# A change to a kernel

A Trainium2 kernel in raw Bass. Each change is traced through the code before it is run; then its result is given, and at the end why.

## The inputs

From the reference program:

~~~python
kernel_name = 'mk_macaron_d1_jaxref_r8_33ad34'
_drawn_inputs = setup_inputs
def setup_inputs(seed: int=0):
    np.random.seed(seed)
    _w = jnp.asarray
    def _L0_attn_setup():
        import jax, jax.numpy as jnp
        import numpy as np
        D_MODEL = 256
        NUM_HEADS = 16
        HEAD_DIM = D_MODEL // NUM_HEADS
        SCALE = HEAD_DIM ** (-0.5)
        ALPHA = 1.0
        key = jax.random.key(seed)
        ks = jax.random.split(key, 9)
        B, T = (2, 256)
        s = 0.02
        w = lambda k: jax.random.normal(k, (D_MODEL, D_MODEL), jnp.float32) * s
        b = lambda k: jax.random.normal(k, (D_MODEL,), jnp.float32) * s
        return {'x': jax.random.normal(ks[0], (B, T, D_MODEL), jnp.float32), 'q_w': w(ks[1]), 'q_b': b(ks[2]), 'k_w': w(ks[3]), 'k_b': b(ks[4]), 'v_w': w(ks[5]), 'v_b': b(ks[6]), 'o_w': w(ks[7]), 'o_b': b(ks[8])}
    _L0_attn_in = _L0_attn_setup()
    def _L0_ffn_setup():
        import jax, jax.numpy as jnp
        import numpy as np
        TOPK = 2
        NORM_TOPK = True
        SCALE = 1.0
        EPS = 1e-09
        key = jax.random.key(seed)
        ks = jax.random.split(key, 9)
        h, i, E = (256, 128, 16)
        std = 0.02
        return {'x': jax.random.normal(ks[0], (1, 256, h), jnp.float32), 'Wr': jax.random.normal(ks[1], (E, h), jnp.float32) * std, 'bias': jnp.zeros((E,), jnp.float32), 'Wg': jax.random.normal(ks[2], (E, h, i), jnp.float32) * std, 'Wu': jax.random.normal(ks[3], (E, h, i), jnp.float32) * std, 'Wd': jax.random.normal(ks[4], (E, i, h), jnp.float32) * std, 'sWg': jax.random.normal(ks[5], (h, i), jnp.float32) * std, 'sWu': jax.random.normal(ks[6], (h, i), jnp.float32) * std, 'sWd': jax.random.normal(ks[7], (i, h), jnp.float32) * std}
    _L0_ffn_in = _L0_ffn_setup()
    _d = {'L0_attn_x': _L0_attn_in['x'], 'L0_attn_q_w': _L0_attn_in['q_w'], 'L0_attn_q_b': _L0_attn_in['q_b'], 'L0_attn_k_w': _L0_attn_in['k_w'], 'L0_attn_k_b': _L0_attn_in['k_b'], 'L0_attn_v_w': _L0_attn_in['v_w'], 'L0_attn_v_b': _L0_attn_in['v_b'], 'L0_attn_o_w': _L0_attn_in['o_w'], 'L0_attn_o_b': _L0_attn_in['o_b'], 'L0_ffn_Wr': _L0_ffn_in['Wr'], 'L0_ffn_bias': _L0_ffn_in['bias'], 'L0_ffn_Wg': _L0_ffn_in['Wg'], 'L0_ffn_Wu': _L0_ffn_in['Wu'], 'L0_ffn_Wd': _L0_ffn_in['Wd'], 'L0_ffn_sWg': _L0_ffn_in['sWg'], 'L0_ffn_sWu': _L0_ffn_in['sWu'], 'L0_ffn_sWd': _L0_ffn_in['sWd']}
    _x0 = _d['L0_attn_x']
    _d['L0_attn_x'] = jax.random.normal(jax.random.fold_in(jax.random.key(seed), 1), (2, 512, 256), dtype=_x0.dtype)
    del _x0
    return _d
def setup_inputs(seed=0):
    import zlib
    import numpy as np
    out = dict(_drawn_inputs(seed))
    spreads = {'L0_ffn_bias': (0.0, 0.8)}
    factors = {'L0_attn_q_w': 8.0,
     'L0_attn_q_b': 64.0,
     'L0_attn_k_w': 8.0,
     'L0_attn_k_b': 22.548,
     'L0_attn_v_b': 8.0,
     'L0_attn_o_b': 2.954,
     'L0_ffn_Wr': 7.39,
     'L0_ffn_Wg': 6.784,
     'L0_ffn_Wu': 6.694,
     'L0_ffn_Wd': 6.69,
     'L0_ffn_sWg': 4.845,
     'L0_ffn_sWu': 4.753,
     'L0_ffn_sWd': 4.769}
    for name, (base, spread) in spreads.items():
        noise = np.random.default_rng([zlib.crc32(name.encode()), seed]).standard_normal(out[name].shape)
        drawn = base * np.exp(spread * noise) if base else spread * noise
        out[name] = jnp.asarray(drawn.astype(out[name].dtype))
    for name, factor in factors.items():
        out[name] = (out[name] * factor).astype(out[name].dtype)
    return out
~~~

## The kernel

This version passes the check below. Parts that the changes do not touch are left out, as marked.

~~~python
from contextlib import ExitStack
import concourse.bass as bass
from concourse import mybir
ALU = mybir.AluOpType
ACT = mybir.ActivationFunctionType
AX = mybir.AxisListType
F32 = mybir.dt.float32
F32R = mybir.dt.float32r
BF16 = mybir.dt.bfloat16
I32 = mybir.dt.int32
U32 = mybir.dt.uint32
P = 128
NEG = -3.0e38
def macaron_kernel(nc, x, q_w, k_w, v_w, o_w, qk_b, v_b, o_b, r_w, r_b, experts, masks, out):
    B, SEQ, D = x.shape
    E = experts.shape[0] - 1
    F = experts.shape[2] // 6
    N = B * SEQ
    NT = N // P
    KT = D // P
    NP_ = NT // 2
    H, HD = 16, 16
    QT = SEQ // P
    NB = (2 * N + E * (P - 1)) // P
    G = 4
    NG = B * H // G
    RING = 4
    XRING = 12
    PEEL = 5
    EPS_LN, EPS_TOP = 1e-5, 1e-9
    WE = KT * 2 * F + D
    GU = 2 * F
    XW = D + 1
    NOWHERE = 1 << 29
    STK = 6 * HD
    STM = STK + 2
    STD = STM + 6
    VW = HD + 1
    assert (P, KT, F, NB, QT) == (128, 2, 128, 31, 4)
    x_v = x.rearrange("b (t p) d -> p (b t) d", p=P)
    out_v = out.rearrange("b (t p) d -> p (b t) d", p=P)
    slots_x = nc.dram_tensor("slots_x", (NB * P, XW), F32, kind="Internal").ap()
    results = nc.dram_tensor("results", (2 * 2 * N, D), F32, kind="Internal").ap()
    parts_d = nc.dram_tensor("parts_d", (2, KT, B, 3, P, SEQ), BF16, kind="Internal").ap()
    with ExitStack() as ctx:
        def sb(name, shape, dt=F32, to=ctx):
            return to.enter_context(nc.sbuf_tensor(name, shape, dt))
        def sem(name):
            return ctx.enter_context(nc.semaphore(name))
        bank = [ctx.enter_context(nc.psum_tensor(f"bank{i}", [P, 512], F32)) for i in range(8)]
# ... lines 51 to 54 left out
        wl = sb("wl", [P, E + 1, WE], F32R)
        rw = [sb(f"rw_{i}", [P, KT, E], F32R) for i in "hl"]
        rw_s = sb("rw_s", [P, KT, E])
        res = sb("res", [P, NT, D])
        xn = sb("xn", [P, NT, XW])
        att = xn
        to_row = sb("to_row", [P, 4, NT], I32)
        ident = sb("ident", [P, P])
        ident_b = sb("ident_b", [P, P], BF16)
        ones_b = sb("ones_b", [P, P], BF16)
        below_b = sb("below_b", [P, P], BF16)
        stats = sb("stats", [P, NT, 6])
        mv = sb("mv", [P, NT, 2])
        rstd = sb("rstd", [P, NT])
        dev = sb("dev", [P, NT])
        warm = sb("warm", [P, 8])
        eps = sb("eps", [P, 1])
        dec = sb("dec", [P, SEQ])
        hide = sb("hide", [P, P], BF16)
        rows_k = sb("rows_k", [6, SEQ], BF16)
        rows_q = sb("rows_q", [8, SEQ], BF16)
        qkb = sb("qkb", [P, 2, KT])
        vb = sb("vb", [P, D])
        ob = sb("ob", [P, D])
        rb = sb("rb", [P, E])
        dn = sb("dn", [P, E])
        kk = sb("kk", [P, NT])
        lt = sb("lt", [P, E, E], BF16)
        bno = sb("bno", [1, NB])
        mx = sb("mx", [P, NT])
        rsum = sb("rsum", [P, NT])
        top = sb("top", [P, 2, NT])
        fst = sb("fst", [P, NT])
        gate = sb("gate", [P, 2, NT])
        nblk = sb("nblk", [P, E])
        base = sb("base", [P, E])
        incl = sb("incl", [1, E])
        bex = sb("bex", [1, NB])
        bexi = sb("bexi", [1, NB + 1], I32)
        slot = sb("slot", [P, 2, NT], U32)
        r1 = ExitStack()
        xnT = [sb(f"xnT_{i}", [P, KT, N], F32R, r1) for i in "hl"]
        r1.close()
        r1 = ExitStack()
        sb("below_wa", [P, 2 * KT * N], F32, r1)
        r0 = ExitStack()
        wa_raw = [sb(f"wa_raw{j}", [P, KT, D], F32, r0) for j in "qkv"]
        r0.close()
        wa_l = [sb(f"wa{j}_l", [P, KT, D], F32R, r1) for j in "qkv"]
        wa = [[sb(f"wa{j}_h", [P, KT, D], F32R, r1), wa_l[j]] for j in range(3)]
        r1.close()
        r6 = ExitStack()
        sb("below_zeros", [P, 2 * KT * N], F32, r6)
        zeros = sb("zeros", [P, 11, XW], F32, r6)
        r6.close()
        ct = [sb(f"ct{i}", [P, 1280]) for i in range(6)]
        r2 = ExitStack()
        r0 = ExitStack()
        place_k = sb("place_k", [6, SEQ], F32, r0)
        place_q = sb("place_q", [8, SEQ], F32, r0)
        r0.close()
# ... lines 116 to 124 left out
        ysb = [sb(f"ysb{i}", [P, D], F32, r2) for i in range(RING)]
        lgT = sb("lgT", [E, N], F32, r2)
        lg = sb("lg", [P, NT, E], F32, r2)
        pr = sb("pr", [P, NT, E], F32, r2)
        tmp = sb("tmp", [P, NT, E], F32, r2)
        oh = sb("oh", [P, 2, NT, E], F32, r2)
        ohs = sb("ohs", [P, NT, E], BF16, r2)
        big = sb("big", [P, NB * E], F32, r2)
        iota_i = sb("iota_i", [P, 512], I32, r2)
        r2.close()
# ... lines 135 to 165 left out
        V = sb("V", [P, NT, H * VW + 16], F32, r5)
# ... lines 167 to 169 left out
        s_small = sem("s_small")
        s_rws = sem("s_rws")
        s_const = sem("s_const")
        s_w = [sem(f"s_w{q}") for q in range(E + 1)]
        s_whi = sem("s_whi")
        s_wlo_v = sem("s_wlo_v")
        s_rw = sem("s_rw")
        s_zero = sem("s_zero")
        s_eps = sem("s_eps")
        s_rb = sem("s_rb")
        s_fill = sem("s_fill")
        s_dv = sem("s_dv")
        s_pool = sem("s_pool")
        s_mv = sem("s_mv")
        s_dev = sem("s_dev")
        s_xn = sem("s_xn")
        s_tr = sem("s_tr")
        s_thi = sem("s_thi")
        s_tlo = sem("s_tlo")
        s_rt = sem("s_rt")
        s_lt = sem("s_lt")
        s_lr = sem("s_lr")
        s_lg = sem("s_lg")
        s_ex = sem("s_ex")
        s_oh = sem("s_oh")
        s_cnt = sem("s_cnt")
        s_rk = sem("s_rk")
        s_slot = sem("s_slot")
        s_bex = sem("s_bex")
        s_sc = [sem(f"s_sc{i}") for i in range(4)]
        s_to = sem("s_to")
        s_xb = [sem(f"s_xb{i}") for i in range(XRING)]
        s_xt = sem("s_xt")
        s_xth = sem("s_xth")
        s_xtl = sem("s_xtl")
        s_gu = sem("s_gu")
        s_sg = sem("s_sg")
        s_hm = sem("s_hm")
        s_ht = sem("s_ht")
        s_hth = sem("s_hth")
        s_htl = sem("s_htl")
        s_y = sem("s_y")
        s_ysh = sem("s_ysh")
        s_ye = sem("s_ye")
        s_ys = [sem(f"s_ys{i}") for i in range(RING)]
        s_yg = [sem(f"s_yg{i}") for i in range(NT)]
        s_cm0 = sem("s_cm0")
        s_cmb = sem("s_cmb")
        s_was = [sem(f"s_was{i}") for i in range(3)]
# ... lines 219 to 256 left out
        EARLY = 8
        NJ = NT + NB
        t_tiles = [(0,), (3, 1), (2,)]
        ct_at = {0: 0, 3: 512, 1: 640, 2: 1024}
        LEAD = 6
# ... lines 262 to 264 left out
        NH = B * H
        def three(eng, to, xs, ws, ins):
            terms = [(k, a, b) for k in range(KT) for a, b in ((0, 0), (0, 1), (1, 0))] if ins is None else ins
            for i, (k, a, b) in enumerate(terms):
                mm = eng.matmul(to, xs(k, a), ws(k, b), start=i == 0, stop=i == len(terms) - 1)
            return mm
        turns = [(n, r) for n in (0, 1) for r in range(NT // 2)]
        turns += [(2, 0), (2, 1), (3, 0), (3, 1), (2, 2), (2, 3), (3, 2), (3, 3)]
        def number(n, r):
            return turns.index((n, r)) + 1
        def turn_bank(n, r):
            return bank[r % 2 + (2 if n == 3 and r < 2 else 0)]
        def turned(n, r, i):
            to, at = (xo, 2 * P * r) if n == 2 and r < 2 else (xnT, 2 * P * r)
            return to[i][:, :, at:at + 2 * P]
        def landed(f, b):
            r = b % XRING
            return s_xb[r], 16 * (f * ((NB - r + XRING - 1) // XRING) + b // XRING + 1)
        def scattered(f, b):
            r = b % RING
            return s_ys[r], 16 * (f * ((NB - r + RING - 1) // RING) + b // RING + 1)
        def over_blocks(step):
            for b in range(NB + 3):
                step(b, [0 <= b - k < NB for k in range(4)])
        block = ctx.enter_context(nc.Block())
        @block.sync
        def _(sp):
            def load_x(r):
                sp.dma_start(res[:, 2 * r:2 * r + 2, :], x_v[:, 2 * r:2 * r + 2, :]).then_inc(s_x[r], 16)
            def load_expert(q):
                sp.dma_start(w_raw[:, order[q], :], experts[order[q]]).then_inc(s_w[q], 16)
            for r in range(NP_):
                load_x(r)
            sp.dma_start(rw_s[:], r_w).then_inc(s_rws, 16)
            sp.dma_start(rb[:], r_b.partition_broadcast(P)).then_inc(s_rb, 16)
            load_expert(0)
            rows_of = slots_x.rearrange("(p a) d -> p a d", p=P)
            sp.wait_ge(s_zero, 2)
            for a, n in ((0, 11), (11, 10), (21, 10)):
                sp.dma_start(rows_of[:, a:a + n, :], zeros[:, 0:n, :]).then_inc(s_fill, 16)
            sp.dma_start(qkb[:], qk_b).then_inc(s_small, 16)
            sp.dma_start(vb[:], v_b.partition_broadcast(P)).then_inc(s_small, 16)
            sp.dma_start(ob[:], o_b.partition_broadcast(P)).then_inc(s_small, 16)
            at = SEQ + 1 + P
            sp.wait_ge(s_place, 2)
            for to in (place_k[0:3, :], place_q[5:8, :]):
                sp.dma_start(to[0:2, :], masks[0:2, at:at + SEQ]).then_inc(s_msk, 16)
                sp.dma_start(to[2:3, :], masks[6:7, at:at + SEQ]).then_inc(s_msk, 16)
            for q in range(1, EARLY + 3):
                load_expert(q)
            for q, (gate_sem, count) in zip(range(EARLY + 3, E + 1, 2), ((s_to, 2), (s_sc[0], 8 * NT), (s_to, 3))):
                sp.wait_ge(gate_sem, count)
                load_expert(q)
                load_expert(q + 1)
            def blocks(f):
                def load(b):
                    sp.dma_start(xb[b % XRING][:], slots_x[b * P:(b + 1) * P, :]).then_inc(s_xb[b % XRING], 16)
                for i in range(4):
                    sp.wait_ge(s_sc[i], 16 * NT // 2 * (f + 1))
                for b in range(XRING):
                    load(b)
                if f == 0:
                    for j, w in enumerate((q_w, k_w, v_w)):
                        sp.dma_start(wa_raw[j][:], w).then_inc(s_was[j], 16)
                    sp.dma_start(dec[:], masks[:, 0:SEQ]).then_inc(s_dcy, 16)
                for b in range(XRING, NB):
                    sp.wait_ge(s_xt, f * NB + b - XRING + 1)
                    sp.wait_ge(*scattered(f, b - XRING))
                    load(b)
            def load_results(f):
                for r in range(RING):
                    sp.wait_ge(s_ys[r], 16 * ((NB - r + RING - 1) // RING) * (f + 1))
                rows_v = results.rearrange("(f k t p) d -> f t p k d", f=2, k=2, p=P)
                for t in range(NT):
                    sp.dma_start(yg[t][:], rows_v[f, t]).then_inc(s_yg[t], 16)
            def attention():
                def store_parts(it):
                    sp.wait_ge(s_pl, it + 1)
                    c, m, op = it // 4, it // 2 % 2, it % 2
                    sp.dma_start(parts_d[op, m, c].rearrange("i p t -> p i t"), part[it % 5][:])\
                        .then_inc(s_pd[it], 16)
                def load_stacks(g):
# ... lines 347 to 353 left out
                    for op, stk in ((1, stk_k), (0, stk_q)):
                        row = 0
                        for a, n in ((0, 3), (1, 2), (2, 1)):
                            src = parts_d[op, hg // 2, c].rearrange("i (d h) t -> d i h t", d=HD)
                            src = src[:, :, hg % 2 * G:(hg % 2 + 1) * G, :].rearrange("d i h t -> d i (h t)")
                            src = src[:, a:a + 1, :].to_broadcast([HD, n, G * SEQ]) if op else src[:, 0:n, :]
                            dst = stk[g % 3][row:row + n * HD, :, :].rearrange("p h t -> p (h t)")
                            sp.dma_start(dst, src).then_inc(s_stk[g % 3], 16)
                            row += n * HD
                def decay_rows(i):
                    for to, own in ((stk_k[i][STM:STD, :, :], rows_k), (stk_q[i][STK:STD, :, :], rows_q)):
                        n = own.shape[0]
                        sp.dma_start(to, own[:, None, :].to_broadcast([n, G, SEQ])).then_inc(s_dec, 16)
                def store_maxima(g):
                    sp.wait_ge(s_mts, g + 1)
                    dst = stk_k[g % 3][STK:STM, :, :].rearrange("a u (i t) -> a (u i) t", t=P)
                    sp.dma_start(dst, mT[g % 2][:]).then_inc(s_mr[g % 2], 16)
# ... lines 371 to 398 left out
        def _(pool):
            steps = [0]
            def link(ins):
                steps[0] += 1
                ins.then_inc(s_pool, 1)
                pool.wait_ge(s_pool, steps[0])
# ... lines 405 to 426 left out
            pool.tensor_copy(ident_b[:], ident[:]).then_inc(s_const, 1)
            link(pool.iota(to_row[:], pattern=[[P, 4 * NT]], base=0, channel_multiplier=1))
            link(pool.memset(hide[:], 0.0))
            pool.affine_select(out=hide[:], in_=hide[:], compare_op=ALU.is_ge, fill=NEG, base=0,
                               pattern=[[1, P]], channel_multiplier=-1).then_inc(s_hide, 1)
            def scatter(f):
                for k in range(2):
                    for half in range(2):
# ... lines 435 to 442 left out
                        pool.wait_ge(s_slot, 2 * f + k + 1)
                        if f == 0 and k == 0 and half == 0:
                            pool.wait_ge(s_fill, 48)
                        for t in tiles:
                            where = bass.IndirectOffsetOnAxis(ap=slot[:, k, t:t + 1], axis=0)
                            pool.indirect_dma_start(slots_x, where, xn[:, t, :], None)\
                                .then_inc(s_sc[2 * k + half], 16)
            def scatter_results(f):
                def step(b, live):
                    if live[3]:
                        c = b - 3
                        pool.wait_ge(*landed(f, c))
                        pool.wait_ge(s_ye, f * NB + c + 1)
                        where = bass.IndirectOffsetOnAxis(ap=xb[c % XRING][:, D:XW].bitcast(U32), axis=0)
                        pool.indirect_dma_start(results, where, ysb[c % RING][:], None, bounds_check=4 * N - 1,
                                                oob_is_err=False).then_inc(s_ys[c % RING], 16)
                over_blocks(step)
            scatter(0)
            pool.wait_ge(s_small, 48)
            pool.tensor_scalar(qkb[:, 0, :], qkb[:, 0, :], HD ** -0.5, None, ALU.mult).then_inc(s_qkb, 1)
            scatter_results(0)
            for b in range(NB - RING, NB):
                pool.wait_ge(*scattered(0, b))
            pool.memset(V[:], 1.0).then_inc(s_vone, 1)
            for it in range(8):
                pool.wait_ge(s_pm, it + 1)
                pool.tensor_tensor(part[it % 5][:, 2, :], pq[it % 2][:], part[it % 5][:, 1, :], ALU.subtract)\
                    .then_inc(s_pl, 1)
            for t in range(NT):
                pool.tensor_tensor(res[:, t, :], res[:, t, :], ob[:], ALU.add).then_inc(s_resb, 1)
            for it in range(3, 8):
                pool.wait_ge(s_pd[it], 16)
# ... lines 475 to 477 left out
            link(pool.tensor_copy(wo[0][:], raw))
            pool.tensor_tensor(wo[1][:], raw, wo[0][:].bitcast(F32), ALU.subtract).then_inc(s_wo, 1)
            scatter(1)
            scatter_results(1)
        @block.scalar
        def _(act):
            loads = [0]
            def load_table(func):
                act.activation(warm[:, loads[0]:loads[0] + 1], eps[:], func)
                loads[0] += 1
            def split_high(q):
                act.wait_ge(s_w[q], 16)
                act.activation(wh[:, order[q], :], w_raw[:, order[q], :], ACT.Copy).then_inc(s_whi, 1)
            def deviation(n, r):
                act.wait_ge(s_mv, NP_ * n + r + 1)
                act.activation(dev[:, 2 * r:2 * r + 2], mv[:, 2 * r:2 * r + 2, 1], ACT.Sqrt, bias=eps[:])\
                    .then_inc(s_dev, 1)
            def turn_high(n, r):
                act.wait_ge(s_tr, number(n, r))
                src = turn_bank(n, r)[:].rearrange("p (k t) -> p k t", k=KT)
                act.activation(turned(n, r, 0), src, ACT.Copy).then_inc(s_thi, 1)
            def hidden(j, par, first):
                act.wait_ge(s_gu, j + 1)
                if not first:
                    act.wait_ge(s_hm, j - 1)
                act.activation(sg[par][:], bank[2 + par][:, 0:F], ACT.Silu).then_inc(s_sg, 1)
            def hidden_high(j, par, first):
                act.wait_ge(s_ht, j + 1)
                if not first:
                    act.wait_ge(s_y, j - 1)
                act.activation(hT[par][0][:], bank[4 + par][:, 0:P], ACT.Copy).then_inc(s_hth, 1)
            def logits_out(f, i):
                act.wait_ge(s_rt, 2 * f + i + 1)
                act.activation(lgT[:, i * 512:(i + 1) * 512], bank[4 + i][0:E, :], ACT.Copy).then_inc(s_lt, 1)
            def ffn(f):
                load_table(ACT.Exp)
                act.wait_ge(s_lg, f + 1)
                act.activation(pr[:], lg[:], ACT.Exp).then_inc(s_ex, 1)
                load_table(ACT.Silu)
                if f == 0:
                    for q in range(1, EARLY):
                        split_high(q)
                for i in range(NT + 2):
                    if i < NT:
                        hidden(f * NJ + i, (f * NJ + i) % 2, i < 2 and not f)
                    if 0 <= i - 1 < NT:
                        hidden_high(f * NJ + i - 1, (f * NJ + i - 1) % 2, i - 1 < 2 and not f)
                    if f == 0 and EARLY + i <= E:
                        split_high(EARLY + i)
                if f == 0:
                    act.wait_ge(s_msk, 64)
                    act.activation(rows_k[:], place_k[:], ACT.Copy).then_inc(s_row, 1)
                    act.activation(rows_q[:], place_q[:], ACT.Copy).then_inc(s_row, 1)
                def step(b, live):
                    j = f * NJ + NT + b
                    if live[0]:
                        act.wait_ge(s_xt, f * NB + b + 1)
                        if b < 2:
                            act.wait_ge(s_gu, j - 1)
                        act.activation(xT[b % 2][0][:], bank[b % 2][:, 0:D].rearrange("p (k t) -> p k t", k=KT),
                                       ACT.Copy).then_inc(s_xth, 1)
                    if live[1]:
                        hidden(j - 1, (j - 1) % 2, False)
                    if live[2]:
                        hidden_high(j - 2, j % 2, False)
                over_blocks(step)
                if f == 0:
                    for j in range(3):
                        act.wait_ge(s_was[j], 16)
                        act.activation(wa[j][0][:], wa_raw[j][:], ACT.Copy, scale=1.0 if j else HD ** -0.5)\
                            .then_inc(s_wah, 1)
            act.wait_ge(s_eps, 1)
            load_table(ACT.Sqrt)
            for r in range(NP_ + 2):
                if r < NP_:
                    deviation(0, r)
                if r == 2:
                    act.wait_ge(s_rws, 16)
                    act.activation(rw[0][:], rw_s[:], ACT.Copy).then_inc(s_rw, 1)
                if r >= 2:
                    turn_high(0, r - 2)
            split_high(0)
            logits_out(0, 0)
            logits_out(0, 1)
            ffn(0)
            def part_high(it):
                m, op = it // 2 % 2, it % 2
                act.wait_ge(s_qk, it + 1)
                if it >= 5:
                    act.wait_ge(s_pd[it - 5], 16)
                act.activation(part[it % 5][:, 0, :], bank[2 + it % 2][:], ACT.Identity, bias=qkb[:, op, m:m + 1])\
                    .then_inc(s_ph, 1)
            load_table(ACT.Sqrt)
# ... lines 571 to 575 left out
            def part_middle(it):
                act.wait_ge(s_pr, it + 1)
                act.activation(part[it % 5][:, 1, :], pq[it % 2][:], ACT.Copy).then_inc(s_pm, 1)
            part_high(0)
            part_high(1)
# ... lines 581 to 593 left out
            part_middle(7)
            load_table(ACT.Exp)
            def out_of_v(g):
                act.wait_ge(s_pv, g + 1)
                if g >= 2:
                    act.wait_ge(s_otr, g - 1)
                if g == 0:
                    for it in range(3, 8):
                        act.wait_ge(s_pd[it], 16)
                act.activation(osb[g % 2][:], bank[6][:], ACT.Copy).then_inc(s_ot, 1)
            for n in range(NH):
                for i, (a, b) in enumerate(((0, 512), (512, 1024), (1024, 1280))):
                    act.wait_ge(s_st, 3 * n + i + 1)
                    if n >= 6 and i == 0:
                        act.wait_ge(s_pv, (n - 6) // G + 1)
                    act.activation(ct[n % 6][:, a:b], bank[2 + i][:, 0:b - a], ACT.Exp).then_inc(s_exp, 1)
                if n % G == 2 and n > G:
                    out_of_v(n // G - 1)
# ... lines 612 to 627 left out
        def _(pe):
            def turn(n, r):
                if r >= 2 and n < 2:
                    pe.wait_ge(s_tlo, number(n, r - 2))
                for k in range(KT):
                    for t in range(2):
                        mm = pe.transpose(turn_bank(n, r)[:, (2 * k + t) * P:(2 * k + t + 1) * P],
                                          xn[:, 2 * r + t, k * P:(k + 1) * P], ident[:])
                mm.then_inc(s_tr, 1)
            def keep_busy(to, n):
                for _ in range(n):
                    pe.matmul(to[:], ident_b[:], below_b[:, None, :].to_broadcast([P, QT, P]), start=True, stop=True,
                              skip_group_check=True)
            def rows(t):
                return lambda k, a: xnT[a][:, k, t * P:(t + 1) * P]
            def gate_up(j, par, first, xs, ws):
                if not first:
                    pe.wait_ge(s_hm, j - 1)
                three(pe, bank[2 + par][:, 0:GU], xs, ws, None).then_inc(s_gu, 1)
            def hidden_turn(j, par, first):
                pe.wait_ge(s_hm, j + 1)
                if not first:
                    pe.wait_ge(s_htl, j - 1)
                pe.transpose(bank[4 + par][:, 0:P], hm[par][:], ident[:]).then_inc(s_ht, 1)
            def down(j, par, wd):
                pe.wait_ge(s_htl, j + 1)
                three(pe, bank[6 + par][:, 0:D], lambda k, a: hT[par][a][:], lambda k, b: wd(b),
                      [(0, 0, 0), (0, 0, 1), (0, 1, 0)]).then_inc(s_y, 1)
            def logits(n, r):
                pe.wait_ge(s_tlo, number(n, r))
                mm = three(pe, bank[4 + r // 2][0:E, r % 2 * 2 * P:(r % 2 + 1) * 2 * P],
                           lambda k, a: rw[a][:, k, :],
                           lambda k, b: xnT[b][:, k, 2 * r * P:2 * (r + 1) * P], None)
                if r % 2:
                    mm.then_inc(s_rt, 1)
            def logits_turn(f, i):
                pe.wait_ge(s_lt, 2 * f + i + 1)
                for t in range(4 * i, 4 * i + 4):
                    mm = pe.transpose(bank[6][:, t * E:(t + 1) * E], lgT[:, t * P:(t + 1) * P], ident[0:E, 0:E])
                mm.then_inc(s_lr, 1)
# ... lines 668 to 682 left out
                def w_s(k, b):
                    return (wh, wl)[b][:, E, k * GU:(k + 1) * GU]
# ... lines 685 to 745 left out
            def v_products(tiles):
                for t in tiles:
                    if t >= QT:
                        pe.wait_ge(s_v, t - QT + 1)
                    three(pe, bank[v_bank[t]][:, 0:D], rows(t), lambda k, b: wa[2][b][:, k, :], None)\
                        .then_inc(s_vp, 1)
            def qk_product(it):
                c, m, op = it // 4, it // 2 % 2, it % 2
                if it >= 2:
                    pe.wait_ge(s_pr, it - 1)
                three(pe, bank[2 + it % 2][:], lambda k, a: wa[op][a][:, k, m * P:(m + 1) * P],
                      lambda k, b: xnT[b][:, k, c * SEQ:(c + 1) * SEQ], None).then_inc(s_qk, 1)
            def score(n, i):
                g, u, num = n // G, n % G, QT * n + QT - 1 - i
                if n % G == 0 and i == QT - 1:
                    pe.wait_ge(s_stk[g % 3], 96 * (g // 3 + 1))
                if num >= 3:
                    pe.wait_ge(s_max, num - 2)
                pe.matmul(bank[s_bank[num % 3]][:, 0:(i + 1) * P], stk_k[g % 3][0:STK, u, i * P:(i + 1) * P],
                          stk_q[g % 3][0:STK, u, 0:(i + 1) * P], start=True, stop=True).then_inc(s_s, 1)
# ... lines 766 to 780 left out
            def maxima_turn(g):
                pe.wait_ge(s_nm, g + 1)
                if g >= 3:
                    pe.wait_ge(s_att, g - 2)
                pe.transpose(bank[7][:].bitcast(BF16)[0:2 * G * QT, 0:P], negm[g % 2][:].rearrange("p a n -> p (a n)"),
                             ident_b[:]).then_inc(s_mt, 1)
# ... lines 787 to 801 left out
            def out_turn(g):
                pe.wait_ge(s_ot, g + 1)
                pe.wait_ge(s_mts, min(g + 3, NG))
                if g >= 1:
                    pe.wait_ge(s_att, g)
                for i in range(QT):
                    mm = pe.transpose(bank[7][:, i * P:(i + 1) * P], osb[g % 2][:, i * P:(i + 1) * P], ident[:])
                mm.then_inc(s_otr, 1)
# ... lines 810 to 835 left out
            def project(t):
                if t >= 2:
                    pe.wait_ge(s_res2, t - 1)
                own = (lambda k, a: xo[a][:, k, t * P:(t + 1) * P]) if t < QT else rows(t)
                three(pe, bank[o_bank[t // QT][t % 2]][:, 0:D], own, lambda k, b: wo[b][:, k, :], None)\
                    .then_inc(s_o, 1)
            for n in range(G - LEAD, NH + G):
# ... lines 843 to 845 left out
                for i in range(QT):
                    if 0 <= ahead < NH:
                        score(ahead, QT - 1 - i)
                    if 0 <= n < NH and i:
                        scores_t(n, i - 1)
                    if i == 1 and ahead % G == 0 and G <= ahead <= NH:
                        maxima_turn(ahead // G - 1)
                    if n >= G:
                        for j in v_steps.get((n % G, i), ()):
                            times_v(n // G - 1, j)
                if n == NH + 3:
                    pe.wait_ge(s_xn, 2 * NP_ + 1)
                    turn(3, 0)
                if n % G == 3 and n > G:
                    out_turn(n // G - 1)
                if n == NH - LEAD:
# ... lines 862 to 880 left out
            for r in (0, 1):
                logits(3, r)
            pe.wait_ge(s_tlo, number(2, 3))
            for t in range(QT, NT):
# ... lines 885 to 890 left out
            for r in (2, 3):
                logits(3, r)
            logits_turn(1, 1)
            ffn(1)
        @block.vector
        def _(dve):
            steps = [0]
            def link(ins):
                steps[0] += 1
                ins.then_inc(s_dv, 1)
                dve.wait_ge(s_dv, steps[0])
            def split_low(q):
                e = order[q]
                dve.wait_ge(s_whi, q + 1)
                dve.tensor_tensor(wl[:, e, :], w_raw[:, e, :], wh[:, e, :].bitcast(F32), ALU.subtract)\
                    .then_inc(s_wlo_v, 1)
            def statistics(r):
                for t in (2 * r, 2 * r + 1):
                    ins = dve.bn_stats(stats[:, t, :], res[:, t, :])
                link(ins)
                for t in (2 * r, 2 * r + 1):
                    ins = dve.bn_aggr(mv[:, t, :], stats[:, t, :])
                ins.then_inc(s_mv, 1)
            def normal_rows(n, r):
                dve.wait_ge(s_dev, NP_ * n + r + 1)
                link(dve.reciprocal(rstd[:, 2 * r:2 * r + 2], dev[:, 2 * r:2 * r + 2]))
                for t in (2 * r, 2 * r + 1):
                    ins = dve.tensor_scalar(xn[:, t, 0:D], res[:, t, :], mv[:, t, 0:1], rstd[:, t:t + 1],
                                            ALU.subtract, ALU.mult)
                ins.then_inc(s_xn, 1)
            def turn_low(n, r):
                dve.wait_ge(s_thi, number(n, r))
                src = turn_bank(n, r)[:].rearrange("p (k t) -> p k t", k=KT)
                dve.tensor_tensor(turned(n, r, 1), src, turned(n, r, 0).bitcast(F32), ALU.subtract).then_inc(s_tlo, 1)
            def over_e(a):
                return a.unsqueeze(2).to_broadcast([P, NT, E])
            def over_t(a):
                return a[:, None, :].to_broadcast([P, NT, E])
            def route(f):
                dve.wait_ge(s_lr, 2 * f + 2)
                if f == 0:
                    dve.wait_ge(s_const, 2)
                    dve.wait_ge(s_rb, 16)
                tt, red = dve.tensor_tensor, dve.tensor_reduce
                link(tt(lg[:], bank[6][:, 0:NT * E].rearrange("p (t e) -> p t e", e=E), over_t(rb[:]), ALU.add))
                link(red(mx[:], lg[:], AX.X, ALU.max))
                tt(lg[:], lg[:], over_e(mx[:]), ALU.subtract).then_inc(s_lg, 1)
                dve.wait_ge(s_ex, f + 1)
                for k in range(2):
                    src = pr
                    if k:
                        link(dve.scalar_tensor_tensor(out=lg[:].rearrange("p t e -> p (t e)"),
                                                      in0=oh[:, 0].rearrange("p t e -> p (t e)"), scalar=-4.0,
                                                      in1=pr[:].rearrange("p t e -> p (t e)"), op0=ALU.mult,
                                                      op1=ALU.add))
                        src = lg
                    link(red(top[:, k, :], src[:], AX.X, ALU.max))
                    link(tt(tmp[:], src[:], over_e(top[:, k, :]), ALU.is_equal))
                    link(tt(tmp[:], tmp[:], over_t(dn[:]), ALU.mult))
                    link(red(fst[:], tmp[:], AX.X, ALU.max))
                    link(tt(oh[:, k], over_t(dn[:]), over_e(fst[:]), ALU.is_equal))
                tt(ohs[:], oh[:, 0], oh[:, 1], ALU.add).then_inc(s_oh, 1)
                link(red(mx[:], pr[:], AX.X, ALU.add))
                link(dve.reciprocal(rsum[:], mx[:]))
                dve.wait_ge(s_cnt, f + 1)
                cnt = big[:, 0:E * NT].rearrange("p (e k) -> p e k", k=NT)
                link(tt(cnt, bank[4][:, 0:E].unsqueeze(2).to_broadcast([P, E, NT]),
                        kk[:, None, :].to_broadcast([P, E, NT]), ALU.is_gt))
                link(red(nblk[:], cnt, AX.X, ALU.add))
                before = big[:, 0:E * E].rearrange("p (e g) -> p e g", g=E)
                link(tt(before, nblk[:, None, :].to_broadcast([P, E, E]), lt[:], ALU.mult))
                link(red(base[:], before, AX.X, ALU.add))
                dve.wait_ge(s_rk, f + 1)
                link(tt(tmp[:], bank[3][:, 0:NT * E].rearrange("p (t e) -> p t e", e=E), over_t(base[:]), ALU.add))
                for k in range(2):
                    link(tt(oh[:, k], oh[:, k], tmp[:], ALU.mult))
                    with nc.allow_low_precision(reason="sums of whole numbers, exact in float32"):
                        red(slot[:, k], oh[:, k], AX.X, ALU.add).then_inc(s_slot, 1)
                link(tt(incl[0:1, 0:E - 1], base[0:1, 1:E], base[0:1, 1:E], ALU.max))
                ends = big[0:1, 0:NB * (E - 1)].rearrange("p (b e) -> p b e", e=E - 1)
                link(tt(ends, incl[:, None, 0:E - 1].to_broadcast([1, NB, E - 1]),
                        bno[:].unsqueeze(2).to_broadcast([1, NB, E - 1]), ALU.is_le))
                with nc.allow_low_precision(reason="sums of whole numbers, exact in float32"):
                    link(red(bex[:], ends, AX.X, ALU.add))
                dve.tensor_scalar(bexi[:, 0:NB], bex[:], float(WE), None, ALU.mult).then_inc(s_bex, 1)
                link(tt(top[:], top[:], rsum[:, None, :].to_broadcast([P, 2, NT]), ALU.mult))
                link(tt(fst[:], top[:, 0, :], top[:, 1, :], ALU.add))
                link(dve.tensor_scalar(fst[:], fst[:], EPS_TOP, None, ALU.add))
                link(dve.reciprocal(rsum[:], fst[:]))
                link(dve.scalar_tensor_tensor(out=gate[:], in0=top[:], scalar=0.5,
                                              in1=rsum[:, None, :].to_broadcast([P, 2, NT]),
                                              op0=ALU.mult, op1=ALU.mult))
            def times_up(j, par, first):
                dve.wait_ge(s_sg, j + 1)
                if not first:
                    dve.wait_ge(s_ht, j - 1)
                dve.tensor_tensor(hm[par][:], sg[par][:], bank[2 + par][:, F:GU], ALU.mult).then_inc(s_hm, 1)
            def hidden_low(j, par):
                dve.wait_ge(s_hth, j + 1)
                dve.tensor_tensor(hT[par][1][:], bank[4 + par][:, 0:P], hT[par][0][:].bitcast(F32), ALU.subtract)\
                    .then_inc(s_htl, 1)
            def ffn(f):
                route(f)
                for i in range(NT + 3):
                    j = f * NJ + i
                    if i < NT:
                        times_up(j, j % 2, f == 0 and i < 2)
                    if 0 <= i - 1 < NT:
                        hidden_low(j - 1, (j - 1) % 2)
                    if 0 <= i - 3 < NT:
                        dve.wait_ge(s_y, j - 2)
                        dve.scalar_tensor_tensor(out=res[:, i - 3, :], in0=bank[6 + (j - 3) % 2][:, 0:D], scalar=0.5,
                                                 in1=res[:, i - 3, :], op0=ALU.mult, op1=ALU.add).then_inc(s_ysh, 1)
                    if f == 0:
                        for q in (i + 1,) if i < 6 else (2 * i - 5, 2 * i - 4):
                            split_low(q)
                def step(b, live):
                    j = f * NJ + NT + b
                    if live[0]:
                        dve.wait_ge(s_xth, f * NB + b + 1)
                        dve.tensor_tensor(xT[b % 2][1][:], bank[b % 2][:, 0:D].rearrange("p (k t) -> p k t", k=KT),
                                          xT[b % 2][0][:].bitcast(F32), ALU.subtract).then_inc(s_xtl, 1)
                    if live[1]:
                        times_up(j - 1, (j - 1) % 2, b - 1 >= 2)
                    if live[2]:
                        hidden_low(j - 2, j % 2)
                    if live[3]:
                        r = (b - 3) % RING
                        dve.wait_ge(s_y, j - 2)
                        if f or b - 3 >= RING:
                            dve.wait_ge(s_ys[r], 16 * ((NB - r + RING - 1) // RING * f + (b - 3) // RING))
                        dve.tensor_copy(ysb[r][:], bank[6 + (j - 3) % 2][:, 0:D]).then_inc(s_ye, 1)
                over_blocks(step)
                dve.wait_ge(s_ysh, NT * (f + 1))
                if f == 0:
                    for j in range(3):
                        dve.wait_ge(s_wah, j + 1)
                        dve.scalar_tensor_tensor(out=wa[j][1][:], in0=wa_raw[j][:], scalar=1.0 if j else HD ** -0.5,
                                                 in1=wa[j][0][:].bitcast(F32), op0=ALU.mult, op1=ALU.subtract)\
                            .then_inc(s_wap, 1)
            def combine(f, r, ks=(0, 1)):
                for k in ks:
                    for t in (2 * r, 2 * r + 1):
                        if k == 0:
                            dve.wait_ge(s_yg[t], 16 * (f + 1))
                        else:
                            dve.wait_ge(s_cm0, NT * f + t + 1)
                        dve.scalar_tensor_tensor(out=res[:, t, :], in0=yg[t][:, k, :],
                                                 scalar=gate[:, k, t:t + 1], in1=res[:, t, :], op0=ALU.mult,
                                                 op1=ALU.add).then_inc((s_cm0, s_cmb)[k], 1)
            def loaded(r):
                dve.wait_ge(s_x[r], 16)
            def router_low():
                dve.wait_ge(s_rw, 1)
                dve.tensor_tensor(rw[1][:], rw_s[:], rw[0][:].bitcast(F32), ALU.subtract).then_inc(s_rw, 1)
            dve.memset(zeros[:, :, 0:D], 0.0).then_inc(s_zero, 1)
            dve.memset(zeros[:, :, D:XW].bitcast(I32), NOWHERE).then_inc(s_zero, 1)
# ... lines 1048 to 1059 left out
            def part_rest(it):
                m, op = it // 2 % 2, it % 2
                dve.wait_ge(s_ph, it + 1)
                if it >= 2:
                    dve.wait_ge(s_pl, it - 1)
                dve.scalar_tensor_tensor(out=pq[it % 2][:], in0=bank[2 + it % 2][:], scalar=qkb[:, op, m:m + 1],
                                         in1=part[it % 5][:, 0, :], op0=ALU.add, op1=ALU.subtract)\
                    .then_inc(s_pr, 1)
            def v_rows(tiles):
                for t in tiles:
                    dve.wait_ge(s_vp, t + 1)
                    to = V[:, t, 0:H * VW].rearrange("p (h w) -> p h w", w=VW)[:, :, 0:HD]
                    dve.tensor_tensor(to, bank[v_bank[t]][:, 0:D].rearrange("p (h w) -> p h w", w=HD),
                                      vb[:].rearrange("p (h w) -> p h w", w=HD), ALU.add).then_inc(s_v, 1)
            combine(0, 0)
            dve.wait_ge(s_cmb, 2)
# ... lines 1076 to 1101 left out
            def maximum(n, i):
                g, num = n // G, QT * n + QT - 1 - i
                dve.wait_ge(s_s, num + 1)
                w = (i + 1) * P
                s_i = bank[s_bank[num % 3]][:, 0:w]
                dve.tensor_tensor_reduce(s_i, s_i, dec[:, SEQ - w:SEQ], 1.0, NEG,
                                         ALU.add, ALU.max, mmax[g % 2][:, n % G * QT + i:n % G * QT + i + 1])\
                    .then_inc(s_max, 1)
            def negated(g):
                if g >= 2:
                    dve.wait_ge(s_mt, g - 1)
                dve.wait_ge(s_max, QT * G * (g + 1))
                link(dve.tensor_scalar(negm[g % 2][:, 0, :], mmax[g % 2][:], -1.0, None, ALU.mult))
                dve.scalar_tensor_tensor(out=negm[g % 2][:, 1, :], in0=mmax[g % 2][:], scalar=-1.0,
                                         in1=negm[g % 2][:, 0, :], op0=ALU.mult, op1=ALU.subtract)\
                    .then_inc(s_nm, 1)
            def normalise(g):
                c, hg = g // 4, g % 4
                if g == 0:
                    dve.wait_ge(s_pd[3], 16)
                    dve.wait_ge(s_pd[4], 16)
                dve.wait_ge(s_otr, g + 1)
                src = bank[7][:].rearrange("p (i u w) -> p i u w", i=QT, w=32)
                link(dve.reciprocal(rc[:], src[:, :, :, HD]))
                to = att[:, c * QT:(c + 1) * QT, hg * G * HD:(hg + 1) * G * HD].rearrange("p i (u w) -> p i u w", w=HD)
                dve.tensor_tensor(to, src[:, :, :, 0:HD], rc[:].unsqueeze(3).to_broadcast([P, QT, G, HD]), ALU.mult)\
                    .then_inc(s_att, 1)
            def maxima_out(n):
                if n % G == 0 and G <= n <= NH:
                    g = n // G - 1
                    dve.wait_ge(s_mt, g + 1)
                    if g >= 2:
                        dve.wait_ge(s_mr[g % 2], 16 * (g // 2))
                    dve.tensor_copy(mT[g % 2][:], bank[7][:].bitcast(BF16)[0:2 * G * QT, 0:P]).then_inc(s_mts, 1)
# ... lines 1136 to 1145 left out
            def projected(r):
                for t in (2 * r, 2 * r + 1):
                    dve.wait_ge(s_o, t + 1)
                    dve.tensor_tensor(res[:, t, :], bank[o_bank[t // QT][t % 2]][:, 0:D], res[:, t, :], ALU.add)\
                        .then_inc(s_res2, 1)
                dve.wait_ge(s_res2, 2 * r + 2)
# ... lines 1152 to 1187 left out
_INS = ["x", "q_w", "k_w", "v_w", "o_w", "qk_b", "v_b", "o_b", "r_w", "r_b", "experts", "masks"]
def _by_partition(a):
    return a.reshape(-1, P, a.shape[1]).transpose(1, 0, 2)
def _masks():
    import numpy as np
    p, c = np.arange(P)[:, None], np.arange(512)[None]
    behind = np.where(c - 384 <= p, c - 384.0 - p, NEG)
    diagonal = np.where(p <= c[:, :P], p - 1.0 * c[:, :P], NEG)
    rows = np.zeros((P, 512))
    tile = c[0] // P
    rows[0] = -(c[0] % P + 1)
    rows[1] = -P * np.maximum(tile - 1, 0)
    rows[2] = -P * (tile == 3)
    rows[3:6], rows[6], rows[7] = 1, tile == 0, tile == 1
    return np.concatenate([behind, p - 127.0, diagonal, rows], axis=1).astype(np.float32)
def _heads_inside(a):
    b = a.reshape(a.shape[:-1] + (-1, 8, 16))
    return b.swapaxes(-1, -2).reshape(a.shape)
def kernel(**inputs):
# ... lines 1207 to 1224 left out
    for name in _INS:
        arrays[f"in_{name}"] = v = np.ascontiguousarray(given[name])
        args.append(nc.dram_tensor(f"in_{name}", v.shape, mybir.dt.from_np(v.dtype), kind="ExternalInput").ap())
    args.append(nc.dram_tensor("out", given["x"].shape, F32, kind="ExternalOutput").ap())
# ... lines 1229 to 1232 left out
~~~

## The check

Each version is built for the chip and then run in the instruction-level simulator with its race detector on. The run must end, and the outputs must be finite and agree with the reference within bounds. A version can fail by a data race, a semaphore race, a deadlock, NaN or inf, wrong values, a read of memory that it has not written, or a refusal by the build. The simulator fills memory that was never written with NaN and refuses most reads of bytes that still belong to an earlier tile.

## Change 1, to the kernel above

~~~diff
--- before.py
+++ after.py
@@ -76,7 +76,7 @@
         qkb = sb("qkb", [P, 2, KT])
         vb = sb("vb", [P, D])
         ob = sb("ob", [P, D])
-        rb = sb("rb", [P, E])
+        rb = sb("rb", [E, 1])
         dn = sb("dn", [P, E])
         kk = sb("kk", [P, NT])
         lt = sb("lt", [P, E, E], BF16)
@@ -88,7 +88,6 @@
         gate = sb("gate", [P, 2, NT])
         nblk = sb("nblk", [P, E])
         base = sb("base", [P, E])
-        incl = sb("incl", [1, E])
         bex = sb("bex", [1, NB])
         bexi = sb("bexi", [1, NB + 1], I32)
         slot = sb("slot", [P, 2, NT], U32)
@@ -191,6 +190,8 @@
         s_lr = sem("s_lr")
         s_lg = sem("s_lg")
         s_ex = sem("s_ex")
+        s_sec = sem("s_sec")
+        s_pk = sem("s_pk")
         s_oh = sem("s_oh")
         s_cnt = sem("s_cnt")
         s_rk = sem("s_rk")
@@ -296,7 +297,7 @@
             for r in range(NP_):
                 load_x(r)
             sp.dma_start(rw_s[:], r_w).then_inc(s_rws, 16)
-            sp.dma_start(rb[:], r_b.partition_broadcast(P)).then_inc(s_rb, 16)
+            sp.dma_start(rb[:], r_b.unsqueeze(1)).then_inc(s_rb, 16)
             load_expert(0)
             rows_of = slots_x.rearrange("(p a) d -> p a d", p=P)
             sp.wait_ge(s_zero, 2)
@@ -508,14 +509,22 @@
                 act.activation(hT[par][0][:], bank[4 + par][:, 0:P], ACT.Copy).then_inc(s_hth, 1)
             def logits_out(f, i):
                 act.wait_ge(s_rt, 2 * f + i + 1)
-                act.activation(lgT[:, i * 512:(i + 1) * 512], bank[4 + i][0:E, :], ACT.Copy).then_inc(s_lt, 1)
+                if f == 0 and i == 0:
+                    act.wait_ge(s_rb, 16)
+                act.activation(lgT[:, i * 512:(i + 1) * 512], bank[4 + i][0:E, :], ACT.Identity, bias=rb[:])\
+                    .then_inc(s_lt, 1)
             def ffn(f):
                 load_table(ACT.Exp)
                 act.wait_ge(s_lg, f + 1)
                 act.activation(pr[:], lg[:], ACT.Exp).then_inc(s_ex, 1)
+                if f == 0:
+                    for q in (1, 2):
+                        split_high(q)
+                act.wait_ge(s_sec, f + 1)
+                act.activation(top[:, 0, :], top[:, 1, :], ACT.Exp).then_inc(s_pk, 1)
                 load_table(ACT.Silu)
                 if f == 0:
-                    for q in range(1, EARLY):
+                    for q in range(3, EARLY):
                         split_high(q)
                 for i in range(NT + 2):
                     if i < NT:
@@ -930,26 +939,27 @@
                 dve.wait_ge(s_lr, 2 * f + 2)
                 if f == 0:
                     dve.wait_ge(s_const, 2)
-                    dve.wait_ge(s_rb, 16)
                 tt, red = dve.tensor_tensor, dve.tensor_reduce
-                link(tt(lg[:], bank[6][:, 0:NT * E].rearrange("p (t e) -> p t e", e=E), over_t(rb[:]), ALU.add))
-                link(red(mx[:], lg[:], AX.X, ALU.max))
-                tt(lg[:], lg[:], over_e(mx[:]), ALU.subtract).then_inc(s_lg, 1)
-                dve.wait_ge(s_ex, f + 1)
-                for k in range(2):
-                    src = pr
-                    if k:
-                        link(dve.scalar_tensor_tensor(out=lg[:].rearrange("p t e -> p (t e)"),
-                                                      in0=oh[:, 0].rearrange("p t e -> p (t e)"), scalar=-4.0,
-                                                      in1=pr[:].rearrange("p t e -> p (t e)"), op0=ALU.mult,
-                                                      op1=ALU.add))
-                        src = lg
-                    link(red(top[:, k, :], src[:], AX.X, ALU.max))
-                    link(tt(tmp[:], src[:], over_e(top[:, k, :]), ALU.is_equal))
-                    link(tt(tmp[:], tmp[:], over_t(dn[:]), ALU.mult))
+                logits = bank[6][:, 0:NT * E].rearrange("p (t e) -> p t e", e=E)
+                rest = big[:, 0:NT * E].rearrange("p (t e) -> p t e", e=E)
+                link(red(mx[:], logits, AX.X, ALU.max))
+                tt(lg[:], logits, over_e(mx[:]), ALU.subtract).then_inc(s_lg, 1)
+                dve.wait_ge(s_lg, f + 1)
+                def first_highest(src, k):
+                    link(dve.scalar_tensor_tensor(out=tmp[:], in0=src, scalar=0.0, in1=over_t(dn[:]), op0=ALU.is_ge,
+                                                  op1=ALU.mult))
                     link(red(fst[:], tmp[:], AX.X, ALU.max))
                     link(tt(oh[:, k], over_t(dn[:]), over_e(fst[:]), ALU.is_equal))
+                first_highest(lg[:], 0)
+                link(dve.scalar_tensor_tensor(out=big[:, 0:NT * E], in0=oh[:, 0].rearrange("p t e -> p (t e)"),
+                                              scalar=NEG, in1=lg[:].rearrange("p t e -> p (t e)"), op0=ALU.mult,
+                                              op1=ALU.add))
+                red(top[:, 1, :], rest, AX.X, ALU.max).then_inc(s_sec, 1)
+                dve.wait_ge(s_sec, f + 1)
+                link(tt(rest, rest, over_e(top[:, 1, :]), ALU.subtract))
+                first_highest(rest, 1)
                 tt(ohs[:], oh[:, 0], oh[:, 1], ALU.add).then_inc(s_oh, 1)
+                dve.wait_ge(s_ex, f + 1)
                 link(red(mx[:], pr[:], AX.X, ALU.add))
                 link(dve.reciprocal(rsum[:], mx[:]))
                 dve.wait_ge(s_cnt, f + 1)
@@ -966,19 +976,20 @@
                     link(tt(oh[:, k], oh[:, k], tmp[:], ALU.mult))
                     with nc.allow_low_precision(reason="sums of whole numbers, exact in float32"):
                         red(slot[:, k], oh[:, k], AX.X, ALU.add).then_inc(s_slot, 1)
-                link(tt(incl[0:1, 0:E - 1], base[0:1, 1:E], base[0:1, 1:E], ALU.max))
                 ends = big[0:1, 0:NB * (E - 1)].rearrange("p (b e) -> p b e", e=E - 1)
-                link(tt(ends, incl[:, None, 0:E - 1].to_broadcast([1, NB, E - 1]),
+                link(tt(ends, base[0:1, None, 1:E].to_broadcast([1, NB, E - 1]),
                         bno[:].unsqueeze(2).to_broadcast([1, NB, E - 1]), ALU.is_le))
                 with nc.allow_low_precision(reason="sums of whole numbers, exact in float32"):
                     link(red(bex[:], ends, AX.X, ALU.add))
                 dve.tensor_scalar(bexi[:, 0:NB], bex[:], float(WE), None, ALU.mult).then_inc(s_bex, 1)
-                link(tt(top[:], top[:], rsum[:, None, :].to_broadcast([P, 2, NT]), ALU.mult))
-                link(tt(fst[:], top[:, 0, :], top[:, 1, :], ALU.add))
-                link(dve.tensor_scalar(fst[:], fst[:], EPS_TOP, None, ALU.add))
-                link(dve.reciprocal(rsum[:], fst[:]))
-                link(dve.scalar_tensor_tensor(out=gate[:], in0=top[:], scalar=0.5,
-                                              in1=rsum[:, None, :].to_broadcast([P, 2, NT]),
+                dve.wait_ge(s_pk, f + 1)
+                link(tt(top[:, 0, :], top[:, 0, :], rsum[:], ALU.mult))
+                link(dve.scalar_tensor_tensor(out=fst[:], in0=rsum[:], scalar=EPS_TOP, in1=top[:, 0, :], op0=ALU.add,
+                                              op1=ALU.add))
+                link(dve.reciprocal(mx[:], fst[:]))
+                dve.scalar_tensor_tensor(out=gate[:, 0, :], in0=rsum[:], scalar=0.5, in1=mx[:], op0=ALU.mult,
+                                         op1=ALU.mult)
+                link(dve.scalar_tensor_tensor(out=gate[:, 1, :], in0=top[:, 0, :], scalar=0.5, in1=mx[:],
                                               op0=ALU.mult, op1=ALU.mult))
             def times_up(j, par, first):
                 dve.wait_ge(s_sg, j + 1)
~~~

### Trace

1. The diff in order.
   - `rb` goes from `[P, E]` to `[E, 1]`, and `incl` goes away. Semaphores `s_sec` and `s_pk` are added.
   - The SP load becomes `r_b.unsqueeze(1)`.
   - `logits_out` becomes Identity with `bias=rb[:]`, after a wait on `s_rb`.
   - ACT `ffn` runs `split_high(1)` and `split_high(2)`, waits on `s_sec`, writes `top[:, 0, :]` from `top[:, 1, :]`, and increments `s_pk`.
   - `route` loses its `s_rb` wait, reads bank 6 twice, selects on `lg` and on `rest` (a view of `big`), and waits on `s_ex` later.
   - `ends` reads `base` directly. The gate arithmetic is rewritten over `top`, `rsum`, `mx` and `fst`.

2. Bias bytes. `r_b` has E = 16 values, since `partition_broadcast(P)` filled `[P, E]` from it. `unsqueeze(1)` gives `[16, 1]`, the shape of the new `rb`, and the DMA adds 16 to `s_rb`. The consumer is `act.activation(lgT[:, i * 512:(i + 1) * 512], bank[4 + i][0:E, :], ACT.Identity, bias=rb[:])` on partitions 0 to 15. The expert index lies on the partitions there, so a per-partition bias is the right one. ScalarE may read PSUM and take a `[P, 1]` pointer bias. The first call waits `s_rb >= 16`; the later calls (i = 1, and f = 1) follow on the same engine, and nothing printed rewrites `rb`. DVE no longer reads `rb`, so its dropped wait leaves nothing unguarded.

3. Memory layout. `rb` and `incl` shrink or disappear ahead of the `r1` overlays, so everything after them moves down together. The overlay filler `[P, 2 * KT * N]` is 4 * 1024 * 4 = 16384 bytes, equal to the two `xnT` tensors of 8192 each. Relative offsets are kept. No space growth arises.

4. Bank 6. Previously one linked op read it; now `red(mx[:], logits...)` and `tt(lg[:], logits, over_e(mx[:]), ALU.subtract)` do. Can PE overwrite it between them? The next visible writer after `logits_turn` is `down`, which waits `s_htl, j + 1`. DVE issues `hidden_low` only after all of `route(f)`, so for j = 0 and for j = NJ the second read comes first. Each op has one PSUM tensor input, which is legal for VectorE. The `keep_busy` calls are in left-out lines, so their target bank cannot be checked.

5. RAW on `mx` and `lg`. The reduce is linked. The subtract increments `s_lg`, and DVE itself waits `s_lg, f + 1` before reading `lg`. The count is one per f, giving 1 then 2, and ACT waits the same value.

6. First choice. `lg` is at most 0 and exactly 0 at the maximum, so `is_ge 0.0` marks the maxima, and multiplying by `dn` and taking the maximum picks the same first expert as before. Output, `in0` and the broadcast `in1` are `[P, NT, E]`, no more dimensions than the old `gate` instruction. Each step in `first_highest` is linked.

7. Second choice. `big = oh * NEG + lg`: the chosen entry becomes about -3.0e38 and the others keep `lg`. Does a later subtract overflow? `top[:, 1, :]` is a modest non-positive number, so `-3.0e38 - top` rounds back to -3.0e38, which is finite. `red(top[:, 1, :], rest, ...)` increments `s_sec`; DVE waits it before reading. `rest - top` is exactly 0 at the runner-up, and a tie gives runner-up 0, still right.

8. `big` as a new early scratch. It holds 496 floats and the view uses 8 * 16 = 128. `rest` is last read in the linked first op of `first_highest(rest, 1)`, before `cnt` writes `big`. In f = 1 the last earlier read is `link(red(bex[:], ends...))`, also closed. What else occupies those bytes? `zeros` is 11 * 257 * 4 = 11308 bytes at the `ct` base, inside the 6 * 5120 bytes of `ct`, so it does not reach `r2`. In f = 1 the write follows `s_lr >= 4`, after PE's attention work. The tensors of lines 135 to 165 are left out, so their exact overlap with `big` is unseen.

9. The moved `s_ex` wait. `s_oh` now fires possibly before ACT has finished `pr`. PE uses `ohs` for counts and ranks in banks 4 and 3. Bank 4's ACT read is ordered by `s_lt`, which `logits_turn` waits on. Bank 3's f = 1 turn is read before `s_tlo`, on which `logits(3, 1)` waits. Neither depended on `s_ex`. DVE now never overwrites `lg` after ACT starts reading it within one f, and `link(red(mx[:], pr[:], ...))` follows `s_ex, f + 1`, so the next f's `lg` write is ordered too.

10. `top` between engines. ACT waits `s_sec`, reads half 1, writes half 0 and increments `s_pk`. DVE meanwhile only reads half 1. Its first read of half 0 follows `dve.wait_ge(s_pk, f + 1)`. For f = 1, DVE's rewrite of half 1 follows that f = 0 wait, and ACT's rewrite of half 0 follows `s_sec >= 2`, which DVE reaches after its linked gate op. Both hazards are ordered.

11. Could the new wait form a cycle? ACT must finish `split_high(1)` and `split_high(2)` first, needing `s_w[1]` and `s_w[2]`. SP issues those loads after `s_zero` and `s_place`, before any wait on `s_to` or `s_sc`. `s_sec` needs only `s_lr`, `s_const`, `s_lg` and DVE work. `s_slot` and `s_bex` are incremented before the `s_pk` wait, so the gated expert loads do not depend on it. No cycle. The split order stays 1, 2, then 3 to 7, so `s_whi` counts match `split_low`.

12. Activation tables. Exp on `top` comes before `load_table(ACT.Silu)`, and the Copies between belong to every set, as the Trainium skill's ScalarE page says of cheap functions. It also says a compiler pass inserts loads where needed.

13. Gate values. The top probability is exp(0) / sum = `rsum`; the second is `top0 * rsum`, linked. `fst = (rsum + 1e-9) + p2`, linked; `mx = 1 / fst`, linked. The gates are 0.5 * p * mx, as before. `gate[:, 0, :]` is not linked itself. The Trainium skill's PSUM page states the VectorE queue is strict FIFO, but its vector page warns that a back-to-back read can be stale. Here the linked `gate[:, 1, :]` stands between it and any reader, and it neither reads nor overwrites `gate[:, 0, :]`.

14. `ends` from `base[0:1, None, 1:E]` has shape `[1, 31, 15]` after broadcasting. The removed `incl` was max(x, x), a copy of the same 15 values, and `base` was linked. The `big` bytes were last read by the linked `red(base[:], before, ...)`.

15. Weighing. The riskiest new access is ACT's write of `top[:, 0, :]` against DVE's use, closed by `dve.wait_ge(s_pk, f + 1)`. The early write into `big` comes next, ordered by linked ops as far as the printed lines show. What remains is unseen: the `keep_busy` bank and the left-out overlays. Arithmetic keeps the same selection, with ties taken on logits rather than on rounded exponentials. The forecast is a pass.

Verdict before the run: it passes the check (chance of passing: 86 in 100).

### Result

The version passed the check. It also gave the right result on a Trainium2 chip.

## Why change 1 passed

A near version failed with a data race:

~~~text
RaceCondition: Single-core race (core 0)
WRITE(top) without proper synchronization with prior op READ(top) which is DVE instruction #44, but this WRITE is only synchronized with DVE instructions through #43.
Prior Instruction I-5887 : DVE TensorTensor wait:S[s_sec]>=1 out=[dt.float32@big_set:[[496, 128], [1, 128]]] in=[dt.float32@big_set:[[496, 128], [1, 128]], dt.float32@top_set+8:[[16, 128], [1, 8], [0, 16]]] op=AluOpType.subtract  update:S[s_dv]++1
Current Instruction I-951 : ACT Activation wait:S[s_sec]>=1 out=[dt.float32@top_set+8:[[16, 128], [1, 8]]] in=[dt.float32@top_set+8:[[16, 128], [1, 8]], 0, 1, 0] func=ActivationFunctionType.Exp  update:S[s_pk]++1
~~~

From that version to this one:

~~~diff
--- before.py
+++ after.py
@@ -522,5 +522,5 @@
                         split_high(q)
                 act.wait_ge(s_sec, f + 1)
-                act.activation(top[:, 1, :], top[:, 1, :], ACT.Exp).then_inc(s_pk, 1)
+                act.activation(top[:, 0, :], top[:, 1, :], ACT.Exp).then_inc(s_pk, 1)
                 load_table(ACT.Silu)
                 if f == 0:
@@ -984,5 +984,5 @@
                 dve.tensor_scalar(bexi[:, 0:NB], bex[:], float(WE), None, ALU.mult).then_inc(s_bex, 1)
                 dve.wait_ge(s_pk, f + 1)
-                link(tt(top[:, 0, :], top[:, 1, :], rsum[:], ALU.mult))
+                link(tt(top[:, 0, :], top[:, 0, :], rsum[:], ALU.mult))
                 link(dve.scalar_tensor_tensor(out=fst[:], in0=rsum[:], scalar=EPS_TOP, in1=top[:, 0, :], op0=ALU.add,
                                               op1=ALU.add))
~~~

The easiest place to break is `top`, which ACT and DVE use at the same time. DVE's `red(top[:, 1, :], rest, AX.X, ALU.max).then_inc(s_sec, 1)` releases ACT, and DVE then reads the same half again in `link(tt(rest, rest, over_e(top[:, 1, :]), ALU.subtract))`. Nothing makes ACT wait for that second read.

The passing line, `act.activation(top[:, 0, :], top[:, 1, :], ACT.Exp).then_inc(s_pk, 1)`, only reads half 1 and writes half 0. Two reads of SBUF bytes, one by ACT and one by DVE, need no order. DVE first touches half 0 after `dve.wait_ge(s_pk, f + 1)`.

The near version wrote the result back to `top[:, 1, :]`. Its message names the pair. I-951 writes `top_set+8`, which is half 1 since NT is 8. I-5887, DVE instruction #44, is the subtract that reads `top_set+8`. The ACT write is synchronized only through #43, which is likely the reduce that raises `s_sec`. The rule comes from the message: a write must be ordered after every earlier read of its bytes, and a semaphore covers only instructions up to the one that raises it.

For f = 1, DVE's rewrite of half 1 follows the f = 0 wait on `s_pk`, and ACT's write of half 0 follows `s_sec >= 2`, after DVE's linked gate operation.

The trace in hindsight. The forecast was right. Step 10 decided it: it separates the halves, "DVE meanwhile only reads half 1", and closes half 0 on the `s_pk` wait.

Step 8 is false in placing `zeros` "at the `ct` base". `below_zeros` stands before it and takes 2 * 2 * 1024 * 4 = 16384 bytes, so `zeros` ends at 16384 + 11308 = 27692. That is still inside the 30720 bytes of `ct`, so the conclusion survives.

Step 8 also left the overlays of lines 135 to 165 open, and step 4 left the `keep_busy` bank open. The simulator run found no race in either, and the chip run gave the right result. Neither run gives the unseen lines themselves.

To carry over. When a second engine is released in the middle of a chain to transform a small buffer, list the reads that the releasing engine still makes after its increment. Check that the second engine writes to other bytes or waits for those reads too, that its write is ordered after the earlier uses of the bytes it writes, and that the next use of those bytes waits on its completion.
